# Attention loop retimed: look-ahead, split and evacuation delays, and the context-division staging buffers

A Trainium2 kernel in raw Bass, reviewed for correctness before it was run.

## The reference

~~~python
import numpy as np
import jax
import jax.numpy as jnp
def _softmax(x, axis=-1):
    return jax.nn.softmax(x, axis=axis)
def _gelu(x):
    return jax.nn.gelu(x, approximate=True)
def _silu(x):
    return jax.nn.silu(x)
def _sigmoid(x):
    return jax.nn.sigmoid(x)
def _layernorm(x, axis=-1, eps=1e-05):
    m = jnp.mean(x, axis=axis, keepdims=True)
    v = jnp.var(x, axis=axis, keepdims=True)
    return (x - m) / jnp.sqrt(v + eps)
def _scatter_add(tgt, idx, src, axis=0):
    return tgt.at[idx].add(src)
def _segment_sum(src, seg, n):
    return jax.ops.segment_sum(src, seg, n)
kernel_name = 'mk_seq_preln_d1_jaxref_r4_43890f'
def setup_inputs(seed: int=0):
    np.random.seed(seed)
    _w = jnp.asarray
    def _L0_attn_setup():
        import jax, jax.numpy as jnp
        import numpy as np
        HEADS = 32
        key = jax.random.key(seed)
        ks = jax.random.split(key, 5)
        H = 1024
        B, S = (2, 512)
        w_scale = 1.0 / np.sqrt(H)
        return {'x': jax.random.normal(ks[0], (B, S, H), dtype=jnp.float32), 'attn_qkvw': jax.random.normal(ks[1], (H, 3 * H), dtype=jnp.float32) * w_scale, 'attn_qkvb': jax.random.normal(ks[2], (3 * H,), dtype=jnp.float32) * 0.02, 'attn_ow': jax.random.normal(ks[3], (H, H), dtype=jnp.float32) * w_scale, 'attn_ob': jax.random.normal(ks[4], (H,), dtype=jnp.float32) * 0.02}
    _L0_attn_in = _L0_attn_setup()
    def _L0_ffn_setup():
        import jax, jax.numpy as jnp
        import numpy as np
        D = 1024
        F = 2752
        B, S = (4, 512)
        key = jax.random.key(seed)
        k_x, k_g, k_u, k_d = jax.random.split(key, 4)
        scale = 0.02
        return {'x': jax.random.normal(k_x, (B, S, D), dtype=jnp.float32), 'W_gate': jax.random.normal(k_g, (F, D), dtype=jnp.float32) * scale, 'W_up': jax.random.normal(k_u, (F, D), dtype=jnp.float32) * scale, 'W_down': jax.random.normal(k_d, (D, F), dtype=jnp.float32) * scale}
    _L0_ffn_in = _L0_ffn_setup()
    _d = {'L0_attn_x': _L0_attn_in['x'], 'L0_attn_attn_qkvw': _L0_attn_in['attn_qkvw'], 'L0_attn_attn_qkvb': _L0_attn_in['attn_qkvb'], 'L0_attn_attn_ow': _L0_attn_in['attn_ow'], 'L0_attn_attn_ob': _L0_attn_in['attn_ob'], 'L0_ffn_W_gate': _L0_ffn_in['W_gate'], 'L0_ffn_W_up': _L0_ffn_in['W_up'], 'L0_ffn_W_down': _L0_ffn_in['W_down']}
    _x0 = _d['L0_attn_x']
    _d['L0_attn_x'] = jax.random.normal(jax.random.fold_in(jax.random.key(seed), 1), (2, 1024, 1024), dtype=_x0.dtype)
    del _x0
    return _d
def reference(L0_attn_x, L0_attn_attn_qkvw, L0_attn_attn_qkvb, L0_attn_attn_ow, L0_attn_attn_ob, L0_ffn_W_gate, L0_ffn_W_up, L0_ffn_W_down):
    def _L0_attn_ref(x, attn_qkvw, attn_qkvb, attn_ow, attn_ob):
        import jax, jax.numpy as jnp
        import numpy as np
        HEADS = 32
        B, S, H = x.shape
        hd = H // HEADS
        scale = 1.0 / np.sqrt(hd)
        qkv = x @ attn_qkvw + attn_qkvb
        qkv = qkv.reshape(B, S, 3, HEADS, hd)
        q = jnp.transpose(qkv[:, :, 0], (0, 2, 1, 3))
        k = jnp.transpose(qkv[:, :, 1], (0, 2, 1, 3))
        v = jnp.transpose(qkv[:, :, 2], (0, 2, 1, 3))
        scores = jnp.einsum('bhqd,bhkd->bhqk', q, k) * scale
        probs = jax.nn.softmax(scores, axis=-1)
        ctx = jnp.einsum('bhqk,bhkd->bhqd', probs, v)
        ctx = jnp.transpose(ctx, (0, 2, 1, 3)).reshape(B, S, H)
        return ctx @ attn_ow + attn_ob
    def _L0_ffn_ref(x, W_gate, W_up, W_down):
        import jax, jax.numpy as jnp
        import numpy as np
        D = 1024
        F = 2752
        B, S = (4, 512)
        out_shape = x.shape[:-1] + (W_down.shape[0],)
        xt = x.reshape(-1, x.shape[-1])
        up = xt @ W_up.T
        gate = jax.nn.silu(xt @ W_gate.T)
        y = gate * up @ W_down.T
        return y.reshape(out_shape)
    x = L0_attn_x
    x = x + _L0_attn_ref(_layernorm(x, axis=-1), L0_attn_attn_qkvw, L0_attn_attn_qkvb, L0_attn_attn_ow, L0_attn_attn_ob)
    x = x + _L0_ffn_ref(_layernorm(x, axis=-1), L0_ffn_W_gate, L0_ffn_W_up, L0_ffn_W_down)
    return x
_drawn_inputs = setup_inputs
def setup_inputs(seed=0):
    import zlib
    import numpy as np
    out = dict(_drawn_inputs(seed))
    spreads = {}
    factors = {'L0_attn_attn_qkvb': 2.756, 'L0_attn_attn_ob': 2.815}
    for name, (base, spread) in spreads.items():
        noise = np.random.default_rng([zlib.crc32(name.encode()), seed]).standard_normal(out[name].shape)
        drawn = base * np.exp(spread * noise) if base else spread * noise
        out[name] = jnp.asarray(drawn.astype(out[name].dtype))
    for name, factor in factors.items():
        out[name] = (out[name] * factor).astype(out[name].dtype)
    return out
~~~

## The kernel before

This version passed the check below.

~~~python
import concourse.bass as bass
from concourse import mybir
from contextlib import ExitStack
B, S, H, HEADS, HD, F = 2, 1024, 1024, 32, 32, 2752
P = 128
KT = H // P
TT = S // P
NF = (F + P - 1) // P
FL = F - (NF - 1) * P
GH = 8
NG = HEADS // GH
VW = 66
NPU = 5
LAG = 3
DIVIDE = 425
AHEAD = 12
EPS = 1e-5
SCALE = HD ** -0.5
def program(nc, x, wqkv, bqk, bv, wo, bo, wg, wu, wd, ident, out):
    f32, f32r = mybir.dt.float32, mybir.dt.float32r
    ALU, ACT, AX = mybir.AluOpType, mybir.ActivationFunctionType, mybir.AxisListType
    queues = {"pe": [], "act": [], "dve": [], "pool": [], "sp": []}
    ctx = ExitStack()
    class Sem:
        def __init__(self, name):
            self.sem, self.n = ctx.enter_context(nc.semaphore(name)), 0
    sems = {}
    def sem(name):
        if name not in sems:
            sems[name] = Sem(name)
        return sems[name]
    def do(eng, fn, s=None, by=1):
        if s is None:
            queues[eng].append(fn)
            return None
        c = sem(s)
        queues[eng].append(lambda e: fn(e).then_inc(c.sem, by))
        c.n += by
        return (s, c.n)
    waited = {}
    def wait(eng, *values):
        for v in values:
            if v is None or waited.get((eng, v[0]), 0) >= v[1]:
                continue
            waited[eng, v[0]] = v[1]
            c, n = sems[v[0]].sem, v[1]
            queues[eng].append(lambda e, c=c, n=n: e.wait_ge(c, n))
    def dma(dst, src, s, eng="sp"):
        dst, src = (a.bitcast(f32) if a.dtype == f32r else a for a in (dst, src))
        return do(eng, lambda e: e.dma_start(dst, src), s, 16)
    def last(*names):
        return [(k, sems[k].n) for k in names if k in sems and sems[k].n]
    class Phase:
        def __init__(self):
            self.stack = ExitStack()
        def sb(self, name, shape, dt=f32):
            return self.stack.enter_context(nc.sbuf_tensor(name, shape, dt))
    with ctx:
        ps = [ctx.enter_context(nc.psum_tensor(f"ps{i}", [P, 512], f32)) for i in range(8)]
        keep = Phase()
        ctx.enter_context(keep.stack)
        idt = keep.sb("idt", [P, P])
        bqk_c = keep.sb("bqk_c", [P, 2 * KT])
        bv_b = keep.sb("bv_b", [P, H])
        mv = keep.sb("mv", [P, TT, 2])
        st6 = keep.sb("st6", [P, TT, 12])
        rs = keep.sb("rs", [P, 5, TT])
        xh = keep.sb("xh", [P, KT, S], f32r)
        xl = keep.sb("xl", [P, KT, S], f32r)
        mx = keep.sb("mx", [P, 2, TT, 2])
        mm = keep.sb("mm", [P, 2, TT])
        zt = [keep.sb(f"zt{i}", [P, HD]) for i in range(2)]
        zone = -(-nc.sbuf_base // 32) * 32
        def at(name, kb, shape, dt=f32):
            return nc.alloc_sbuf_tensor_at(name, shape, dt, offset=zone + int(1024 * kb))
        wh = at("wh", 0, [P, 2, KT, 256], f32r)
        wl = at("wl", 16, [P, 2, KT, 256], f32r)
        wraw = at("wraw", 32, [P, KT, 256])
        stg = [at(f"stg{i}", 40 + 4 * i, [P, 2, 512], f32r) for i in range(2)]
        qst = [at(f"qst{i}", 48 + 8 * i, [98, S], f32r) for i in range(3)]
        kst = [at(f"kst{i}", 52 + 8 * i, [98, S], f32r) for i in range(3)]
        pu = [at(f"pu{i}", 72 + 4 * i, [P, 512]) for i in range(NPU)]
        pl = [at(f"pl{i}", 72 + 4 * i, [P, 512], f32r) for i in range(NPU)]
        ph = [at(f"ph{i}", 74 + 4 * i, [P, 512], f32r) for i in range(NPU)]
        uu = [at(f"uu{i}", 92 + 4 * i, [65, S]) for i in range(2)]
        vtmp = [at(f"vtmp{i}", 100 + i, [P, 256]) for i in range(2)]
        mh = at("mh", 102, [TT, 2, P], f32r)
        ml = at("ml", 103, [TT, 2, P], f32r)
        vt = [at(f"vt{i}", (104, 120.5)[i], [P, TT, GH, VW], f32r) for i in range(2)]
        ln_x = [at(f"ln_x{i}", 80 + 4 * i, [P, H]) for i in range(4)]
        ln_n = [at(f"ln_n{i}", 40 + 4 * i, [P, H]) for i in range(2)]
        oh = [at(f"oh{i}", (0, 8, 80, 88)[i], [P, KT, 256], f32r) for i in range(4)]
        ol = [at(f"ol{i}", (16, 24, 96, 104)[i], [P, KT, 256], f32r) for i in range(4)]
        oraw = at("oraw", 32, [P, KT, 256])
        ca2, cb2, cr2 = ([at(f"{n}{i}", (40, 112)[i] + k, [P, 512]) for i in range(2)] for n, k in (("ca", 0), ("cb", 2), ("cr", 4)))
        y = at("y", 48, [P, TT, H])
        nn = [at(f"nn{i}", (112, 116, 120, 124, 128, 132, 32, 36)[i], [P, H]) for i in range(TT)]
        bo_b = at("bo_b", 132, [P, H])
        gh = [at(f"gh{i}", 8 * i, [P, KT, P], f32r) for i in range(3)]
        gl = [at(f"gl{i}", 8 * i + 4, [P, KT, P], f32r) for i in range(3)]
        graw = [at(f"graw{i}", 24 + 4 * i, [P, KT, P]) for i in range(2)]
        draw = at("draw", 32, [P, H])
        sg = [at(f"sg{i}", 40 + 2 * i, [P, 512]) for i in range(2)]
        hf = [at(f"hf{i}", 44 + 2 * i, [P, 512]) for i in range(2)]
        hh = [at(f"hh{i}", (96, 104, 80, 88)[i], [P, S], f32r) for i in range(4)]
        hl = [at(f"hl{i}", (100, 108, 84, 92)[i], [P, S], f32r) for i in range(4)]
        dh = [at(f"dh{i}", 112 + 8 * i, [P, H], f32r) for i in range(3)]
        dl = [at(f"dl{i}", 116 + 8 * i, [P, H], f32r) for i in range(3)]
        q_d = nc.dram_tensor("q_d", (B, HEADS, 96, S), f32, kind="Internal").ap()
        k_d = nc.dram_tensor("k_d", (B, HEADS, 96, S), f32, kind="Internal").ap()
        c_d = nc.dram_tensor("c_d", (B, 2, H, S), f32, kind="Internal").ap()
        z_d = nc.dram_tensor("z_d", (B, HEADS, S), f32, kind="Internal").ap()
        r_d = nc.dram_tensor("r_d", (B, HEADS, S), f32, kind="Internal").ap()
        dma(idt[:, :], ident, "d_const")
        dma(bqk_c[:, :], bqk, "d_const")
        const = dma(bv_b[:, :], bv.partition_broadcast(P), "d_const")
        def mm3(dst, ah, al, bh, bl, n, i, tag=None):
            for j, (l, r) in enumerate(((ah, bh), (al, bh), (ah, bl))):
                last = i == n - 1 and j == 2
                t = do("pe", lambda e, l=l, r=r, j=j, last=last: e.matmul(dst, l, r, start=(i == 0 and j == 0), stop=last),
                       tag if last else None)
            return t
        def normalise(tiles, src, dst, ready, free):
            a0, a1 = tiles[0], tiles[-1] + 1
            for t in tiles:
                wait("dve", *ready[t])
                for j in range(2):
                    a = do("dve", lambda e, t=t, j=j: e.bn_stats(st6[:, t, 6 * j:6 * j + 6], src(t)[:, 512 * j:512 * j + 512]), "v_st")
            wait("dve", a)
            for t in tiles:
                a = do("dve", lambda e, t=t: e.bn_aggr(mv[:, t, :], st6[:, t, :]), "v_st")
            wait("dve", a)
            v, s, r, u, q = (rs[:, i, a0:a1] for i in range(5))
            a = do("dve", lambda e: e.tensor_scalar(v, mv[:, a0:a1, 1], EPS, None, ALU.add), "v_var")
            wait("act", a)
            b = do("act", lambda e: e.activation(s, v, ACT.Sqrt), "a_sd")
            wait("dve", b)
            c = do("dve", lambda e: e.reciprocal(r, s), "v_st")
            wait("dve", c)
            c = do("dve", lambda e: e.tensor_tensor(u, r, r, ALU.mult), "v_st")
            wait("dve", c)
            c = do("dve", lambda e: e.tensor_tensor(u, u, v, ALU.mult), "v_st")
            wait("dve", c)
            c = do("dve", lambda e: e.tensor_scalar(u, u, -0.5, 1.5, ALU.mult, ALU.add), "v_st")
            wait("dve", c)
            c = do("dve", lambda e: e.tensor_tensor(q, r, u, ALU.mult), "v_st")
            wait("dve", c)
            done = {}
            for t in tiles:
                wait("dve", *free(t))
                done[t] = do("dve", lambda e, t=t: e.tensor_scalar(dst(t)[:, :], src(t), mv[:, t, 0:1], rs[:, 4, t:t + 1],
                                                                   ALU.subtract, ALU.mult), "v_n")
            return done
        def transposed(t, src, ready, bank_free, x_free):
            for g in range(2):
                n = 2 * (t % 2) + g
                bk = ps[n]
                wait("pe", ready, const, bank_free[n])
                for k in range(4):
                    a = do("pe", lambda e, k=k, g=g, bk=bk: e.transpose(
                        bk[:, P * k:P * k + P], src[:, P * (4 * g + k):P * (4 * g + k) + P], idt[:, :]), "p_tr" if k == 3 else None)
                wait("act", a, *x_free)
                pv = bk[:, :].rearrange("p (k c) -> p k c", k=4)
                oh_, ol_ = (z[:, 4 * g:4 * g + 4, P * t:P * t + P] for z in (xh, xl))
                c = do("act", lambda e, o=oh_, pv=pv: e.activation(o, pv, ACT.Copy), "a_xh")
                wait("dve", c, *x_free)
                bank_free[n] = c = do("dve", lambda e, o=ol_, o2=oh_, pv=pv: e.tensor_tensor(o, pv, o2, ALU.subtract), "v_xl")
            return a, c
        def first_norm(b):
            mem = last("p_y")
            loads, tr, nd = {}, {}, {}
            def load(t):
                wait("sp", *mem, nd.get(t - 4))
                loads[t] = dma(ln_x[t % 4][:, :], x[b, P * t:P * t + P, :], f"d_x{t}")
            for t in range(4):
                load(t)
            yield
            small = last("a_sg", "v_h", "a_hh", "v_hl")
            xfree = last("p_g")
            bank_free = {n: None for n in range(4)}
            for t0 in range(0, TT, 2):
                tiles = [t0, t0 + 1]
                nd.update(normalise(tiles, lambda t: ln_x[t % 4][:, :], lambda t: ln_n[t % 2], {t: [loads[t]] for t in tiles},
                                    lambda t: [tr.get(t - 2)] + small))
                if t0 == 0:
                    yield
                    wait("pe", *small)
                for t in tiles:
                    if t + 4 < TT:
                        load(t + 4)
                    tr[t], c = transposed(t, ln_n[t % 2], nd[t], bank_free, xfree)
                    yield c
        def attention(b, norm):
            deferred = []
            def defer(units, fn):
                deferred.append([units, fn])
            def due():
                for d in deferred:
                    d[0] -= 1
                for d in [d for d in deferred if d[0] <= 0]:
                    deferred.remove(d)
                    d[1]()
            def settled(ready, key):
                while key not in ready:
                    due()
                return ready[key]
            weights_free = last("p_g", "v_gl", "a_gh", "g_dl")
            units = [(g, what) for g in range(NG) for what in (2, 0, 1)]
            w_ready, w_done = {}, {}
            raw_free = [None]
            def load_unit(i):
                g, what = units[i]
                slot = i % 2
                if i:
                    settled(w_ready, i - 1)
                wait("sp", raw_free[0], *weights_free)
                d = dma(wraw[:, :, :], wqkv[what, g], "d_w")
                def part(n):
                    z = slice(2 * n, 2 * n + 2)
                    wait("pool", d, w_done.get(i - 2), *weights_free)
                    a = do("pool", lambda e: e.tensor_scalar(wh[:, slot, z], wraw[:, z, :], 1.0, 0.0, ALU.mult, ALU.add), "g_wh")
                    def low():
                        wait("dve", a, w_done.get(i - 2))
                        b = do("dve", lambda e: e.tensor_tensor(wl[:, slot, z], wraw[:, z, :], wh[:, slot, z], ALU.subtract), "v_wl")
                        if n == 3:
                            raw_free[0] = w_ready[i] = b
                    defer(2, low)
                for n in range(4):
                    defer(5 + n, lambda n=n: part(n))
            nload = [0]
            def loaded(i):
                while nload[0] <= min(i, len(units) - 1):
                    load_unit(nload[0])
                    nload[0] += 1
            bank_free, nbank = {0: None, 1: None}, [0]
            stg_free, nstg = [None, None], [0]
            qk_ready = {}
            v_ready = {}
            v_free = {}
            def bg_bank():
                n = nbank[0] % 2
                nbank[0] += 1
                return n, ps[6 + n]
            def v_group(g):
                i = 3 * g
                loaded(i + 1)
                vv = vt[g % 2]
                wait("pe", settled(w_ready, i))
                for t in range(TT):
                    nb, bgb = bg_bank()
                    wait("pe", settled(bank_free, nb), x_ready.get(t))
                    for k in range(KT):
                        z = slice(P * t, P * t + P)
                        a = mm3(bgb[:, 0:256], xh[:, k, z], xl[:, k, z], wh[:, i % 2, k, :], wl[:, i % 2, k, :], KT, k, "p_v")
                        yield 1.5
                    evacuate_v(g, t, a, nb, bgb)
                w_done[i] = a
                loaded(i + 2)
            vtmp_free, nv = [None, None], [0]
            def evacuate_v(g, t, a, nb, bgb):
                n = nv[0] % 2
                nv[0] += 1
                src = vtmp[n][:, :].rearrange("p (h d) -> p h d", d=HD)
                hi, lo = vt[g % 2][:, t, :, 0:HD], vt[g % 2][:, t, :, HD:2 * HD]
                bank_free.pop(nb, None)
                def biased():
                    wait("dve", a, vtmp_free[n], const, *tail_free)
                    bank_free[nb] = c = do("dve", lambda e: e.tensor_tensor(
                        vtmp[n][:, :], bgb[:, 0:256], bv_b[:, 256 * g:256 * g + 256], ALU.add), "v_v")
                    defer(1, lambda: high(c))
                def high(c):
                    wait("act", c, v_free.get(g - 2), *tail_free)
                    c = do("act", lambda e: e.activation(hi, src, ACT.Copy), "a_vh")
                    defer(1, lambda: low(c))
                def low(c):
                    wait("dve", c, v_free.get(g - 2))
                    vtmp_free[n] = c = do("dve", lambda e: e.tensor_tensor(lo, src, hi, ALU.subtract), "v_vl")
                    if t == TT - 1:
                        v_ready[g] = c
                defer(1, biased)
            def qk_chunk(c, what):
                i = 3 * (c // 2) + 1 + what
                loaded(i)
                wait("pe", settled(w_ready, i))
                cols = slice(P * (c % 2), P * (c % 2) + P)
                for half in range(2):
                    z = slice(512 * half, 512 * half + 512)
                    nb, bgb = bg_bank()
                    wait("pe", settled(bank_free, nb))
                    for k in range(KT):
                        a = mm3(bgb[:, :], wh[:, i % 2, k, cols], wl[:, i % 2, k, cols], xh[:, k, z], xl[:, k, z], KT, k, "p_qk")
                        yield 3
                    evacuate_qk(c, what, half, a, nb, bgb)
                if c % 2:
                    w_done[i] = a
                    loaded(i + 2)
            def evacuate_qk(c, what, half, a, nb, bgb):
                z = slice(512 * half, 512 * half + 512)
                sl = nstg[0] % 2
                nstg[0] += 1
                bias = bqk_c[:, KT * what + c:KT * what + c + 1]
                bank_free.pop(nb, None)
                def high():
                    wait("act", a, stg_free[sl], const, *last("p_tr"))
                    d = do("act", lambda e: e.activation(stg[sl][:, 0, :], bgb[:, :], ACT.Identity, bias=bias), "a_qh")
                    defer(1, lambda: low(d))
                def low(d):
                    wait("dve", d, stg_free[sl])
                    bank_free[nb] = d = do("dve", lambda e: e.scalar_tensor_tensor(
                        stg[sl][:, 1, :], bgb[:, :], bias, stg[sl][:, 0, :], ALU.add, ALU.subtract), "v_ql")
                    wait("sp", d)
                    dst, three = (q_d, (0, 0, 1)) if what == 0 else (k_d, (0, 1, 0))
                    for r, part in enumerate(three):
                        for h in range(4 * c, 4 * c + 4):
                            o = HD * (h - 4 * c)
                            d = dma(dst[b, h, HD * r:HD * r + HD, z], stg[sl][o:o + HD, part, :], f"d_stg{sl}")
                    stg_free[sl] = d
                    qk_ready.setdefault(c, []).append(d)
                defer(1, high)
            def background():
                for c in range(1, KT):
                    if c % 2 == 0:
                        yield from v_group(c // 2)
                    yield from qk_chunk(c, 0)
                    yield from qk_chunk(c, 1)
            st_done, stack_ready, m_ready = {}, {}, {}
            st_free, a_free, pv_free = [None] * 2, [None] * 2, [None] * 2
            p_free = [None] * NPU
            u_free = [None] * 2
            seen = {"a": 0, "st": 0}
            ones = []
            def load_stack(j):
                if j >= HEADS:
                    return
                while len(qk_ready.get(j // 4, ())) < 4:
                    due()
                wait("sp", *qk_ready[j // 4], st_done.get(j - 3))
                dma(qst[j % 3][0:96, :], q_d[b, j], f"d_st{j % 3}")
                stack_ready[j] = dma(kst[j % 3][0:96, :], k_d[b, j], f"d_st{j % 3}")
            def scores(j, t, half):
                wait("pe", stack_ready[j])
                if True:
                    n = seen["a"] % 2
                    seen["a"] += 1
                    bk = ps[2 + n]
                    wait("pe", a_free[n])
                    a = do("pe", lambda e, half=half, bk=bk: e.matmul(
                        bk[:, :], qst[j % 3][0:96, P * t:P * t + P], kst[j % 3][0:96, 512 * half:512 * half + 512],
                        start=True, stop=True), "p_a")
                    wait("dve", a)
                    a_free[n] = do("dve", lambda e, half=half, bk=bk: e.reduce_max(mx[:, j % 2, t, half:half + 1], bk[:, :], AX.X), "v_mx")
                if t == TT - 1 and half == 1:
                    wait("dve", a_free[0], a_free[1])
                    a = do("dve", lambda e: e.reduce_max(mm[:, j % 2, :], mx[:, j % 2, :, :], AX.X), "v_mm")
                    defer(2, lambda: maximum_to_rows(j, a))
            def maximum_to_rows(j, a):
                n = seen["a"] % 2
                seen["a"] += 1
                bk = ps[2 + n]
                wait("pe", a, a_free[n])
                a = do("pe", lambda e: e.transpose(bk[0:TT, 0:P], mm[:, j % 2, :], idt[:, :]), "p_m")
                def split():
                    wait("dve", a, m_ready.get(j - 2))
                    c = do("dve", lambda e: e.tensor_copy(mh[:, j % 2, :], bk[0:TT, 0:P]), "v_mh")
                    wait("dve", c)
                    a_free[n] = c = do("dve", lambda e: e.tensor_tensor(ml[:, j % 2, :], bk[0:TT, 0:P], mh[:, j % 2, :], ALU.subtract), "v_ml")
                    wait("sp", c)
                    dma(qst[j % 3][96:97, :], mh[:, j % 2, :], f"d_m{j % 2}")
                    m_ready[j] = dma(qst[j % 3][97:98, :], ml[:, j % 2, :], f"d_m{j % 2}")
                defer(1, split)
            pend = []
            def probs(j, t, half):
                if t == 0:
                    wait("pe", settled(m_ready, j), *ones)
                if True:
                    n = seen["st"]
                    seen["st"] += 1
                    bk, sl = ps[n % 2], n % NPU
                    wait("pe", st_free[n % 2])
                    a = do("pe", lambda e, half=half, bk=bk: e.matmul(
                        bk[:, :], kst[j % 3][:, P * t:P * t + P], qst[j % 3][:, 512 * half:512 * half + 512],
                        start=True, stop=True), "p_st")
                    st_done[j] = a
                    wait("act", a, p_free[sl])
                    e1 = do("act", lambda e, sl=sl, bk=bk: e.activation(pu[sl][:, :], bk[:, :], ACT.Exp, scale=SCALE), "a_p")
                    st_free[n % 2] = e2 = do("act", lambda e, sl=sl, bk=bk: e.activation(ph[sl][:, :], bk[:, :], ACT.Exp, scale=SCALE), "a_ph")
                    rest.append((j, t, half, sl, n, e2))
            rest = []
            def remainder(j, t, half, sl, n, e2):
                if True:
                    eng = "pool" if n % 16 in POOL_PL else "dve"
                    wait(eng, e2, p_free[sl])
                    d = do(eng, lambda e, sl=sl: e.tensor_tensor(pl[sl][:, :], pu[sl][:, :], ph[sl][:, :], ALU.subtract),
                           "g_pl" if eng == "pool" else "v_pl")
                    pend.append((j, t, half, sl, e2, d))
            def context(j, t, half, sl, ready_h, ready_l):
                g = j // GH
                bk = ps[4 + half]
                vv = vt[g % 2][:, t, j % GH, 0:65]
                if t == 0:
                    wait("pe", pv_free[half], settled(v_ready, g))
                wait("pe", ready_h)
                do("pe", lambda e: e.matmul(bk[0:65, :], vv, ph[sl][:, :], start=(t == 0), stop=False))
                wait("pe", ready_l)
                a = do("pe", lambda e: e.matmul(bk[0:65, :], vv, pl[sl][:, :], start=False, stop=(t == TT - 1)), "p_pv")
                p_free[sl] = a
                if t == TT - 1:
                    if j % GH == GH - 1:
                        v_free[g] = a
                    n = j % 2
                    def evacuate():
                        wait("act", a, u_free[n])
                        pv_free[half] = c = do("act", lambda e: e.activation(
                            uu[n][:, 512 * half:512 * half + 512], bk[0:65, :], ACT.Copy), "a_u")
                        if half == 1:
                            wait("sp", c)
                            dma(c_d[b, 0, HD * j:HD * j + HD, :], uu[n][0:HD, :], f"d_u{n}")
                            dma(c_d[b, 1, HD * j:HD * j + HD, :], uu[n][HD:2 * HD, :], f"d_u{n}")
                            u_free[n] = dma(z_d[b, j:j + 1, :], uu[n][64:65, :], f"d_u{n}")
                            if j % 4 == 3:
                                sums.append((j // 4, u_free[0], u_free[1]))
                    defer(1, evacuate)
            sums, inverse_ready, c_ready = [], {}, {}
            zt_free, c_free = [None, None], [None, None]
            wo_free, wo_ready = [None], {}
            def inverse(c, *stored):
                n = c % 2
                flat = lambda d: d[b, 4 * c:4 * c + 4, :].rearrange("h (a n) -> (h a) n", n=HD)
                wait("sp", *stored, zt_free[n])
                d = dma(zt[n][:, :], flat(z_d), f"d_z{n}")
                def divide():
                    wait("dve", d)
                    a = do("dve", lambda e: e.reciprocal(zt[n][:, :], zt[n][:, :]), "v_r")
                    wait("sp", a)
                    zt_free[n] = inverse_ready[c] = dma(flat(r_d), zt[n][:, :], f"d_r{n}")
                defer(3, divide)
            def divided(c, half, eng, n=0):
                settled(inverse_ready, c)
                ca, cb, cr = ca2[n], cb2[n], cr2[n]
                z, q = slice(P * c, P * c + P), slice(512 * half, 512 * half + 512)
                wait("sp", c_free[n], inverse_ready[c], *last("d_stg0", "d_stg1", "d_u0", "d_u1"), *(last("p_pv", "v_vl") if n else []))
                dma(ca[:, :], c_d[b, 0, z, q], f"d_c{n}")
                dma(cb[:, :], c_d[b, 1, z, q], f"d_c{n}")
                for i in range(4):
                    d = dma(cr[HD * i:HD * i + HD, :], r_d[b, 4 * c + i, q].partition_broadcast(HD), f"d_c{n}")
                taken = last("p_qk", "p_v")
                def work():
                    wait(eng, d)
                    a = do(eng, lambda e: e.tensor_tensor(ca[:, :], ca[:, :], cb[:, :], ALU.add), "g_c")
                    wait(eng, a)
                    a = do(eng, lambda e: e.tensor_tensor(ca[:, :], ca[:, :], cr[:, :], ALU.mult), "g_c")
                    defer(2, lambda: high(a))
                def high(a):
                    wait("act", a, *taken)
                    a = do("act", lambda e: e.activation(xh[:, c, q], ca[:, :], ACT.Copy), "a_ch")
                    defer(1, lambda: low(a))
                def low(a):
                    wait("dve", a, *taken)
                    c_free[n] = c_ready[c, half] = do("dve", lambda e: e.tensor_tensor(
                        xl[:, c, q], ca[:, :], xh[:, c, q], ALU.subtract), "v_cl")
                defer(3, work)
            def load_wo(i, eng, *free):
                wait("sp", wo_free[0], *free)
                d = dma(oraw[:, :, :], wo[i], "d_o")
                def part(n):
                    z = slice(2 * n, 2 * n + 2)
                    wait(eng, d, *free)
                    if eng == "pool":
                        a = do("pool", lambda e: e.tensor_scalar(oh[i][:, z], oraw[:, z, :], 1.0, 0.0, ALU.mult, ALU.add), "g_oh")
                    else:
                        a = do("act", lambda e: e.activation(oh[i][:, z], oraw[:, z, :], ACT.Copy), "a_oh")
                    def low():
                        wait("dve", a, *free)
                        o = do("dve", lambda e: e.tensor_tensor(ol[i][:, z], oraw[:, z, :], oh[i][:, z], ALU.subtract), "v_ol")
                        if n == 3:
                            wo_free[0] = wo_ready[i] = o
                    defer(2, low)
                for n in range(4):
                    defer(5 + n, lambda n=n: part(n))
            def run(gen):
                for _ in gen:
                    due()
            x_ready = {}
            loaded(0)
            tail_free = last("p_y", "v_y")
            wait("pe", *tail_free)
            first_v = v_group(0)
            for t in range(TT):
                x_ready[t] = next(norm)
                for _ in range(KT if t else 0):
                    next(first_v, None)
                    due()
            run(first_v)
            wait("pe", *last("v_xl"))
            run(qk_chunk(0, 0))
            run(qk_chunk(0, 1))
            while len(qk_ready.get(0, ())) < 4:
                due()
            mem = last("d_out", "v_y", "p_y", "v_n")
            wait("dve", *mem)
            for i in range(3):
                ones.append(do("dve", lambda e, i=i: e.memset(kst[i][96:98, :].bitcast(f32), -1.0), "v_one"))
            for i in range(2):
                ones.append(do("dve", lambda e, i=i: e.memset(vt[i][:, :, :, 64:65].bitcast(f32), 1.0), "v_one"))
            wait("sp", *mem)
            wait("act", *mem)
            wait("pool", *mem)
            wait("pe", *last("v_xl"))
            load_stack(0)
            load_stack(1)
            marks = [(0, 96), (48, 288), (80, 384), (112, 576), (144, 672), (176, 864), (208, 960)]
            def target(s):
                for (s0, w0), (s1, w1) in zip(marks, marks[1:]):
                    if s <= s1:
                        return w0 + (w1 - w0) * (s - s0) / (s1 - s0)
                return 1e9
            bg, spent = background(), 0
            def fill(s):
                nonlocal spent
                while spent < target(s) + 4:
                    w = next(bg, None)
                    if w is None:
                        break
                    spent += w
            for i in range(2 * AHEAD):
                scores(i // 16, i // 2 % TT, i % 2)
                due()
                while spent < 4 * (i + 1):
                    spent += next(bg)
            for u in range(2 * HEADS * TT):
                j, t, half = u // 16, u // 2 % TT, u % 2
                if u % 16 == 0:
                    load_stack(j + 2)
                if sums and u % 4 == 2:
                    inverse(*sums.pop(0))
                if u >= DIVIDE and (u - DIVIDE) % 6 == 0 and (u - DIVIDE) // 6 < 14:
                    n = (u - DIVIDE) // 6
                    divided(n // 2, n % 2, "pool")
                if u in (DIVIDE, DIVIDE + 30):
                    load_wo(int(u > DIVIDE), "pool", *last("p_qk", "p_v", "v_wl"))
                probs(j, t, half)
                if len(rest) > 1:
                    remainder(*rest.pop(0))
                n = u + 2 * AHEAD
                if n < 2 * HEADS * TT:
                    scores(n // 16, n // 2 % TT, n % 2)
                due()
                if len(pend) > LAG:
                    context(*pend.pop(0))
                fill((u + 1) / 2)
            while rest:
                remainder(*rest.pop(0))
            while pend:
                context(*pend.pop(0))
                due()
            while deferred:
                due()
            inverse(*sums.pop(0))
            for half in range(2):
                divided(KT - 1, half, "dve", half)
            for half in range(2):
                settled(c_ready, (KT - 1, half))
            return c_ready, wo_ready, load_wo, settled
        def project(b, gone, c_ready, wo_ready, load_wo, settled):
            wait("sp", *gone)
            settled(wo_ready, 1)
            load_wo(2, "act", *gone)
            xd = [dma(y[:, t, :], x[b, P * t:P * t + P, :], f"d_x{t}") for t in range(TT)]
            bod = dma(bo_b[:, :], bo.partition_broadcast(P), "d_bo")
            settled(wo_ready, 2)
            load_wo(3, "act", *gone)
            settled(wo_ready, 3)
            ybo = []
            for t in range(TT):
                wait("pool", xd[t], bod)
                ybo.append(do("pool", lambda e, t=t: e.tensor_tensor(y[:, t, :], y[:, t, :], bo_b[:, :], ALU.add), "g_y"))
            bank_free = [None] * 8
            wait("pe", *last("a_ph", "a_p", "v_mx", "v_ml", "a_u", "v_v", "v_ql"))
            yd, nd, half_done = {}, {}, {}
            for half in range(2):
                for ts in ((0, 1, 2, 3), (4, 5, 6, 7)):
                    for cs in (range(KT - 1), (KT - 1,)):
                        for t in ts:
                            bk = ps[t]
                            q = slice(P * t, P * t + P)
                            wait("pe", bank_free[t], wo_ready[2 * half], wo_ready[2 * half + 1])
                            for c in cs:
                                wait("pe", c_ready[c, t // 4])
                                for n in range(2):
                                    z = slice(256 * n, 256 * n + 256)
                                    for j, (l, r) in enumerate(((xh, oh), (xl, oh), (xh, ol))):
                                        end = c == KT - 1 and j == 2
                                        a = do("pe", lambda e, l=l, r=r, c=c, n=n, j=j, end=end, q=q, z=z, bk=bk, half=half: e.matmul(
                                            bk[:, z], l[:, c, q], r[2 * half + n][:, c, :], start=(c == 0 and j == 0 and n == 0),
                                            stop=end, skip_group_check=True), "p_o" if end and n == 1 else None)
                            if c == KT - 1:
                                wait("dve", a, ybo[t])
                                z = slice(512 * half, 512 * half + 512)
                                bank_free[t] = yd[t, half] = do("dve", lambda e, t=t, z=z, bk=bk: e.tensor_tensor(
                                    y[:, t, z], bk[:, :], y[:, t, z], ALU.add), "v_y")
                                if half == 1 and t % 2 == 1:
                                    tiles = [t - 1, t]
                                    nd.update(normalise(tiles, lambda t: y[:, t, :], lambda t: nn[t],
                                                        {t: [yd[t, 0], yd[t, 1]] for t in tiles}, lambda t: last("g_y", "v_ol")))
                half_done[half] = a
            return nd, half_done, bank_free
        def ffn(b, nd, half_done, o_free, before_last):
            width = [P] * (NF - 1) + [FL]
            graw_free, gready, gfree = [None] * 2, {}, {}
            draw_free, dready, dfree = [None], {}, {}
            def load_gu(i):
                if i >= 2 * NF:
                    return
                f, w = divmod(i, 2)[0], width[i // 2]
                src = (wg, wu)[i % 2]
                r, sl = graw[i % 2], i % 3
                wait("sp", graw_free[i % 2], half_done[0])
                a = dma(r[:, :, :], src[f], f"d_g{i % 2}")
                wait("act", a, gfree.get(i - 3), half_done[0])
                a = do("act", lambda e: e.activation(gh[sl][:, :, :], r[:, :, :], ACT.Copy), "a_gh")
                wait("dve", a, gfree.get(i - 3))
                graw_free[i % 2] = gready[i] = do("dve", lambda e: e.tensor_tensor(gl[sl][:, :, :], r[:, :, :], gh[sl][:, :, :], ALU.subtract), "v_gl")
            def load_d(f):
                if f >= NF:
                    return
                sl, w = f % 3, width[f]
                wait("sp", draw_free[0], *n_gone)
                a = dma(draw[0:w, :], wd[P * f:P * f + w, :], "d_d")
                wait("pool", a, dfree.get(f - 3))
                a = do("pool", lambda e: e.tensor_scalar(dh[sl][0:w, :], draw[0:w, :], 1.0, 0.0, ALU.mult, ALU.add), "g_dh")
                wait("pool", a)
                draw_free[0] = dready[f] = do("pool", lambda e: e.tensor_tensor(dl[sl][0:w, :], draw[0:w, :], dh[sl][0:w, :], ALU.subtract), "g_dl")
            hready, hfree = {}, {}
            sg_free, hf_free = [None] * 2, [None] * 2
            ny = [0]
            ysum = {}
            def gate_up(f):
                w = width[f]
                for what in range(2):
                    i = 2 * f + what
                    wait("pe", gready[i])
                    for half in range(2):
                        z = slice(512 * half, 512 * half + 512)
                        bk = ps[2 * what + half]
                        wait("pe", gfree_b[2 * what + half])
                        if f == 0:
                            wait("pe", *x_ready[4 * half:4 * half + 4])
                        for k in range(KT):
                            a = mm3(bk[0:w, :], gh[i % 3][:, k, 0:w], gl[i % 3][:, k, 0:w], xh[:, k, z], xl[:, k, z], KT, k, "p_g")
                        if what == 0:
                            wait("act", a, sg_free[half])
                            gfree_b[half] = sgd[half] = do("act", lambda e, half=half, bk=bk: e.activation(
                                sg[half][0:w, :], bk[0:w, :], ACT.Silu), "a_sg")
                        else:
                            wait("dve", a, sgd[half], hf_free[half])
                            gfree_b[2 + half] = sg_free[half] = c = do("dve", lambda e, half=half, bk=bk: e.tensor_tensor(
                                hf[half][0:w, :], bk[0:w, :], sg[half][0:w, :], ALU.mult), "v_h")
                            wait("act", c, hfree.get(f - 4))
                            c = do("act", lambda e, half=half, z=z: e.activation(hh[f % 4][0:w, z], hf[half][0:w, :], ACT.Copy), "a_hh")
                            wait("dve", c, hfree.get(f - 4))
                            hf_free[half] = c = do("dve", lambda e, half=half, z=z: e.tensor_tensor(
                                hl[f % 4][0:w, z], hf[half][0:w, :], hh[f % 4][0:w, z], ALU.subtract), "v_hl")
                            hready.setdefault(f, []).append(c)
                    gfree[i] = a
            def down(fs):
                for t in range(TT):
                    for half in range(2):
                        n = ny[0] % 4
                        ny[0] += 1
                        bk = ps[4 + n]
                        z = slice(512 * half, 512 * half + 512)
                        q = slice(P * t, P * t + P)
                        wait("pe", yfree[n])
                        for i, f in enumerate(fs):
                            w = width[f]
                            wait("pe", *hready[f], dready[f])
                            a = mm3(bk[:, :], hh[f % 4][0:w, q], hl[f % 4][0:w, q], dh[f % 3][0:w, z], dl[f % 3][0:w, z], len(fs), i, "p_y")
                        wait("dve", a, ysum.get((t, half)))
                        ysum[t, half] = yfree[n] = do("dve", lambda e, t=t, z=z, bk=bk: e.tensor_tensor(y[:, t, z], bk[:, :], y[:, t, z], ALU.add), "v_y")
                    if fs[-1] == NF - 1:
                        wait("sp", yfree[n], ysum[t, 0])
                        dma(out[b, P * t:P * t + P, :], y[:, t, :], "d_out")
                for f in fs:
                    hfree[f] = dfree[f] = a
            sgd = [None] * 2
            groups = [[f, f + 1] for f in range(0, NF, 2)]
            for i in range(3):
                load_gu(i)
            bank_free = dict(enumerate(o_free[:4]))
            x_ready = []
            for t in range(TT):
                x_ready.append(transposed(t, nn[t], nd[t], bank_free, [half_done[1]])[1])
            gfree_b = [bank_free[n] for n in range(4)]
            yfree = o_free[4:]
            n_gone = last("p_tr")
            load_d(0)
            load_d(1)
            todo = []
            for f in range(NF):
                gate_up(f)
                if f == NF - 1:
                    before_last()
                load_gu(2 * f + 3)
                load_gu(2 * f + 4)
                if todo and f % 2 == 0:
                    fs = todo.pop(0)
                    down(fs)
                    if f == NF - 2:
                        before_last()
                    load_d(fs[-1] + 1)
                    load_d(fs[-1] + 2)
                if f % 2 == 1:
                    todo.append(groups[f // 2])
            for fs in todo:
                down(fs)
        norm = first_norm(0)
        next(norm)
        next(norm)
        for b in range(B):
            got = attention(b, norm)
            gone = last("p_pv", "p_st", "p_a", "p_m", "a_u", "a_p", "a_ph", "v_pl", "g_pl", "v_mx", "v_mm", "v_ml", "d_m0", "d_m1", "d_u0", "d_u1",
                        "v_vl", "d_st0", "d_st1", "d_st2")
            nd, half_done, o_free = project(b, gone, *got)
            norm = first_norm(b + 1) if b + 1 < B else iter(())
            ffn(b, nd, half_done, o_free, lambda: next(norm, None))
        wait("sp", *last(*sems))
        block = ctx.enter_context(nc.Block())
        def play(name):
            def body(e):
                for fn in queues[name]:
                    fn(e)
            return body
        block.tensor(play("pe"))
        block.scalar(play("act"))
        block.vector(play("dve"))
        block.gpsimd(play("pool"))
        block.sync(play("sp"))
POOL_PL = (1, 4, 7, 10, 13)
def kernel(L0_attn_x, L0_attn_attn_qkvw, L0_attn_attn_qkvb, L0_attn_attn_ow, L0_attn_attn_ob,
           L0_ffn_W_gate, L0_ffn_W_up, L0_ffn_W_down):
    import numpy as np
    import concourse.bacc as bacc
    from concourse.bass_utils import run_bass_kernel_spmd
    c = np.ascontiguousarray
    qkvb = np.asarray(L0_attn_attn_qkvb)
    def rows_first(w):
        pad = np.zeros((NF * P, H), w.dtype)
        pad[:F] = w
        return c(pad.reshape(NF, P, KT, P).transpose(0, 3, 2, 1))
    arrays = {
        "x": c(np.asarray(L0_attn_x)),
        "wqkv": c(np.asarray(L0_attn_attn_qkvw).reshape(KT, P, 3, NG, 256).transpose(2, 3, 1, 0, 4)),
        "bqk": c(qkvb[:2 * H].reshape(2 * KT, P).T),
        "bv": c(qkvb[2 * H:]),
        "wo": c(np.asarray(L0_attn_attn_ow).reshape(KT, P, 4, 256).transpose(2, 1, 0, 3)),
        "bo": c(np.asarray(L0_attn_attn_ob)),
        "wg": rows_first(np.asarray(L0_ffn_W_gate)),
        "wu": rows_first(np.asarray(L0_ffn_W_up)),
        "wd": c(np.asarray(L0_ffn_W_down).T),
        "ident": np.eye(P, dtype=np.float32),
    }
    nc = bacc.Bacc("TRN2", target_bir_lowering=False, num_devices=1)
    args = [nc.dram_tensor(f"in_{n}", a.shape, mybir.dt.from_np(a.dtype), kind="ExternalInput").ap() for n, a in arrays.items()]
    args.append(nc.dram_tensor("out_0", (B, S, H), mybir.dt.float32, kind="ExternalOutput").ap())
    program(nc, *args)
    r = run_bass_kernel_spmd(nc, [{f"in_{n}": a for n, a in arrays.items()}], core_ids=[0])
    return r.results[0]["out_0"]
~~~

## The change

The change retunes the attention loop of a hand-synchronised pre-LN transformer layer. Row-maximum splitting and context evacuation are queued at once, the score look-ahead drops from 12 to 11 pairs, and the softmax-division steps are spread over more loop units. Division of finished context chunks on Pool now alternates between two staging slots. The second slot lies in the V buffer of head group 2 and waits only for that group's last context matmul. Three `if True:` wrappers are also removed.

~~~diff
--- before.py
+++ after.py
@@ -11,10 +11,10 @@
 NG = HEADS // GH
 VW = 66
 NPU = 5
 LAG = 3
-DIVIDE = 425
-AHEAD = 12
+DIVIDE = 420
+AHEAD = 11
 EPS = 1e-5
 SCALE = HD ** -0.5
 def program(nc, x, wqkv, bqk, bv, wo, bo, wg, wu, wd, ident, out):
     f32, f32r = mybir.dt.float32, mybir.dt.float32r
@@ -338,18 +338,17 @@
                 dma(qst[j % 3][0:96, :], q_d[b, j], f"d_st{j % 3}")
                 stack_ready[j] = dma(kst[j % 3][0:96, :], k_d[b, j], f"d_st{j % 3}")
             def scores(j, t, half):
                 wait("pe", stack_ready[j])
-                if True:
-                    n = seen["a"] % 2
-                    seen["a"] += 1
-                    bk = ps[2 + n]
-                    wait("pe", a_free[n])
-                    a = do("pe", lambda e, half=half, bk=bk: e.matmul(
-                        bk[:, :], qst[j % 3][0:96, P * t:P * t + P], kst[j % 3][0:96, 512 * half:512 * half + 512],
-                        start=True, stop=True), "p_a")
-                    wait("dve", a)
-                    a_free[n] = do("dve", lambda e, half=half, bk=bk: e.reduce_max(mx[:, j % 2, t, half:half + 1], bk[:, :], AX.X), "v_mx")
+                n = seen["a"] % 2
+                seen["a"] += 1
+                bk = ps[2 + n]
+                wait("pe", a_free[n])
+                a = do("pe", lambda e, half=half, bk=bk: e.matmul(
+                    bk[:, :], qst[j % 3][0:96, P * t:P * t + P], kst[j % 3][0:96, 512 * half:512 * half + 512],
+                    start=True, stop=True), "p_a")
+                wait("dve", a)
+                a_free[n] = do("dve", lambda e, half=half, bk=bk: e.reduce_max(mx[:, j % 2, t, half:half + 1], bk[:, :], AX.X), "v_mx")
                 if t == TT - 1 and half == 1:
                     wait("dve", a_free[0], a_free[1])
                     a = do("dve", lambda e: e.reduce_max(mm[:, j % 2, :], mx[:, j % 2, :, :], AX.X), "v_mm")
                     defer(2, lambda: maximum_to_rows(j, a))
@@ -366,34 +365,32 @@
                     a_free[n] = c = do("dve", lambda e: e.tensor_tensor(ml[:, j % 2, :], bk[0:TT, 0:P], mh[:, j % 2, :], ALU.subtract), "v_ml")
                     wait("sp", c)
                     dma(qst[j % 3][96:97, :], mh[:, j % 2, :], f"d_m{j % 2}")
                     m_ready[j] = dma(qst[j % 3][97:98, :], ml[:, j % 2, :], f"d_m{j % 2}")
-                defer(1, split)
+                split()
             pend = []
             def probs(j, t, half):
                 if t == 0:
                     wait("pe", settled(m_ready, j), *ones)
-                if True:
-                    n = seen["st"]
-                    seen["st"] += 1
-                    bk, sl = ps[n % 2], n % NPU
-                    wait("pe", st_free[n % 2])
-                    a = do("pe", lambda e, half=half, bk=bk: e.matmul(
-                        bk[:, :], kst[j % 3][:, P * t:P * t + P], qst[j % 3][:, 512 * half:512 * half + 512],
-                        start=True, stop=True), "p_st")
-                    st_done[j] = a
-                    wait("act", a, p_free[sl])
-                    e1 = do("act", lambda e, sl=sl, bk=bk: e.activation(pu[sl][:, :], bk[:, :], ACT.Exp, scale=SCALE), "a_p")
-                    st_free[n % 2] = e2 = do("act", lambda e, sl=sl, bk=bk: e.activation(ph[sl][:, :], bk[:, :], ACT.Exp, scale=SCALE), "a_ph")
-                    rest.append((j, t, half, sl, n, e2))
+                n = seen["st"]
+                seen["st"] += 1
+                bk, sl = ps[n % 2], n % NPU
+                wait("pe", st_free[n % 2])
+                a = do("pe", lambda e, half=half, bk=bk: e.matmul(
+                    bk[:, :], kst[j % 3][:, P * t:P * t + P], qst[j % 3][:, 512 * half:512 * half + 512],
+                    start=True, stop=True), "p_st")
+                st_done[j] = a
+                wait("act", a, p_free[sl])
+                e1 = do("act", lambda e, sl=sl, bk=bk: e.activation(pu[sl][:, :], bk[:, :], ACT.Exp, scale=SCALE), "a_p")
+                st_free[n % 2] = e2 = do("act", lambda e, sl=sl, bk=bk: e.activation(ph[sl][:, :], bk[:, :], ACT.Exp, scale=SCALE), "a_ph")
+                rest.append((j, t, half, sl, n, e2))
             rest = []
             def remainder(j, t, half, sl, n, e2):
-                if True:
-                    eng = "pool" if n % 16 in POOL_PL else "dve"
-                    wait(eng, e2, p_free[sl])
-                    d = do(eng, lambda e, sl=sl: e.tensor_tensor(pl[sl][:, :], pu[sl][:, :], ph[sl][:, :], ALU.subtract),
-                           "g_pl" if eng == "pool" else "v_pl")
-                    pend.append((j, t, half, sl, e2, d))
+                eng = "pool" if n % 16 in POOL_PL else "dve"
+                wait(eng, e2, p_free[sl])
+                d = do(eng, lambda e, sl=sl: e.tensor_tensor(pl[sl][:, :], pu[sl][:, :], ph[sl][:, :], ALU.subtract),
+                       "g_pl" if eng == "pool" else "v_pl")
+                pend.append((j, t, half, sl, e2, d))
             def context(j, t, half, sl, ready_h, ready_l):
                 g = j // GH
                 bk = ps[4 + half]
                 vv = vt[g % 2][:, t, j % GH, 0:65]
@@ -418,9 +415,9 @@
                             dma(c_d[b, 1, HD * j:HD * j + HD, :], uu[n][HD:2 * HD, :], f"d_u{n}")
                             u_free[n] = dma(z_d[b, j:j + 1, :], uu[n][64:65, :], f"d_u{n}")
                             if j % 4 == 3:
                                 sums.append((j // 4, u_free[0], u_free[1]))
-                    defer(1, evacuate)
+                    evacuate()
             sums, inverse_ready, c_ready = [], {}, {}
             zt_free, c_free = [None, None], [None, None]
             wo_free, wo_ready = [None], {}
             def inverse(c, *stored):
@@ -432,14 +429,14 @@
                     wait("dve", d)
                     a = do("dve", lambda e: e.reciprocal(zt[n][:, :], zt[n][:, :]), "v_r")
                     wait("sp", a)
                     zt_free[n] = inverse_ready[c] = dma(flat(r_d), zt[n][:, :], f"d_r{n}")
-                defer(3, divide)
+                defer(6, divide)
             def divided(c, half, eng, n=0):
                 settled(inverse_ready, c)
                 ca, cb, cr = ca2[n], cb2[n], cr2[n]
                 z, q = slice(P * c, P * c + P), slice(512 * half, 512 * half + 512)
-                wait("sp", c_free[n], inverse_ready[c], *last("d_stg0", "d_stg1", "d_u0", "d_u1"), *(last("p_pv", "v_vl") if n else []))
+                wait("sp", c_free[n], inverse_ready[c], *last("d_stg0", "d_stg1", "d_u0", "d_u1"), v_free[NG - 2] if n else None)
                 dma(ca[:, :], c_d[b, 0, z, q], f"d_c{n}")
                 dma(cb[:, :], c_d[b, 1, z, q], f"d_c{n}")
                 for i in range(4):
                     d = dma(cr[HD * i:HD * i + HD, :], r_d[b, 4 * c + i, q].partition_broadcast(HD), f"d_c{n}")
@@ -448,18 +445,18 @@
                     wait(eng, d)
                     a = do(eng, lambda e: e.tensor_tensor(ca[:, :], ca[:, :], cb[:, :], ALU.add), "g_c")
                     wait(eng, a)
                     a = do(eng, lambda e: e.tensor_tensor(ca[:, :], ca[:, :], cr[:, :], ALU.mult), "g_c")
-                    defer(2, lambda: high(a))
+                    defer(3, lambda: high(a))
                 def high(a):
                     wait("act", a, *taken)
                     a = do("act", lambda e: e.activation(xh[:, c, q], ca[:, :], ACT.Copy), "a_ch")
                     defer(1, lambda: low(a))
                 def low(a):
                     wait("dve", a, *taken)
                     c_free[n] = c_ready[c, half] = do("dve", lambda e: e.tensor_tensor(
                         xl[:, c, q], ca[:, :], xh[:, c, q], ALU.subtract), "v_cl")
-                defer(3, work)
+                defer(5, work)
             def load_wo(i, eng, *free):
                 wait("sp", wo_free[0], *free)
                 d = dma(oraw[:, :, :], wo[i], "d_o")
                 def part(n):
@@ -534,9 +531,9 @@
                 if sums and u % 4 == 2:
                     inverse(*sums.pop(0))
                 if u >= DIVIDE and (u - DIVIDE) % 6 == 0 and (u - DIVIDE) // 6 < 14:
                     n = (u - DIVIDE) // 6
-                    divided(n // 2, n % 2, "pool")
+                    divided(n // 2, n % 2, "pool", n % 2)
                 if u in (DIVIDE, DIVIDE + 30):
                     load_wo(int(u > DIVIDE), "pool", *last("p_qk", "p_v", "v_wl"))
                 probs(j, t, half)
                 if len(rest) > 1:
~~~

## The check

The check is the build for the chip, then a run in the instruction-level simulator with its race detector on. The run must end, and the outputs must be finite and agree with the reference within bounds. The ways it can end:

A. it passes
B. a data race: two accesses to the same memory (SBUF, PSUM or DRAM) that nothing orders, a PSUM bank conflict among them
C. a semaphore race: a wait that different increments can meet, or an increment or clear that is not ordered with a wait and can change what the wait sees
D. deadlock or hang: instructions wait on each other for ever, whether the build finds the cycle, the simulator stops, or the run times out
E. NaN or inf turns up in an output or on the way
F. wrong values: finite, but they differ from the reference by more than the check allows
G. a read of memory that was never written or still holds another tile's data, or an access out of bounds
H. the build refuses the kernel: no space, an operand or instruction that the hardware rules do not allow, or a check of the builder such as low-precision accumulation
I. the chip stops the program with an error

## The review, before the run

**Second division slot, `ca2[1]`, `cb2[1]`, `cr2[1]` (least trust).**
- They lie at 112–118 KB. `vt[0]` covers 104–120.5 KB and `vt[1]` starts at 120.5, so of these two slot 1 overlaps only `vt[0]`, which holds groups 0 and 2.
- Group 2's last reader is context (23, 7, 1), unit 383. A context is queued four units after its `probs`, at u=387. The first slot-1 call is at u=426, so `v_free[NG - 2]` exists and holds the half-1 value of `p_pv`.
- PE completes in order, so that count covers every group-2 matmul.
- The dropped `v_vl` wait is implied. PE passed `settled(v_ready, g)`, DVE's `low` waited for ACT's `a_vh`, and PE waited for `*ones`.
- Group 3 writes only `vt[1]`. For batch 1 the ones column is written again by memset.

**Slot reuse.**
- Calls come every 6 units, so each slot repeats every 12. A call at u=420 runs `work` at 424, `high` at 427 and `low` at 428. `c_free[0]` is therefore set before u=432; slot 1 goes 426, 434, 438.
- `c_free` is a `v_cl` value that follows ACT's read, which follows Pool's reads, so the next DMA is ordered after all of them.
- The last Pool call, (6,1) at 498, finishes at 506. The tail calls for c=7 find both `c_free` entries set.

**DIVIDE = 420 against the background work.**
- Slot 0 overlaps `stg`, `wh`/`wl` are replaced by `oh`/`ol`, and `xh` is overwritten, so projections must be fully queued first.
- Background cost is 3·96 + 14·48 = 960. At u=412, target+4 is 959.5; at u=413 it is 961, so the generator ends there.
- The final `high` runs at 414. `low` and its store DMAs run at 415. `last("d_stg0", "d_stg1", ...)`, `taken` and the `load_wo` waits at 420 therefore see final counts.
- `load_wo(1)` at 450 comes after `wo_free[0]`, set at about 429.

**AHEAD = 11.**
- The prologue queues scores 0–21 and the loop queues u+22, which covers all 512.
- The furthest head is j+2, loaded at u=16j. `load_stack` waits for `st_done[j-1]`, queued at 16j−1.
- The last score of head j is at 16j−7 and its maximum at 16j−6, before `probs(j,0,0)` at 16j.
- The prologue leaves background cost at 90 instead of 96, and the fill at u=0 catches up. V group 2 starts near u=160 (`v_free[0]` is set near 131). Group 3 starts near 286 (`v_free[1]` near 259). Neither `.get` returns None.

**Immediate `split()`.** `a_free[n]` is set before any later score can take that bank. DVE waits for `p_m` and the earlier `m_ready`. SP waits for `v_ml` before its `d_m` DMAs, and rows 96–97 of the query slot are free because `load_stack(j)` already waited. Rewriting `mm` follows DVE's wait on `p_m`.

**Immediate `evacuate()`.** ACT waits for `p_pv` and `u_free[n]`. `pv_free[half]` is set before the next head's t=0 context. `sums` is filled at u≡3 mod 4 and consumed three units later. At the end it holds only chunk 7, so `inverse(*sums.pop(0))` takes the right one.

**`divide` delayed to 6.** Chunk 6 is inverted at u=454 and divided at 459, and is needed at 492. `zt` repeats every 64 units.

**Semaphores.**
- `g_c` is raised by Pool and, for chunk 7, by DVE. DVE's `low` for (6,1) waited for ACT, which waited for Pool's last count, so the DVE increments come after.
- `d_c1` has six DMAs in flight and is awaited at its full count. The next set is issued only after `c_free[1]`.

**Deadlock.** Every wait names an increment already queued, so the queue order is a valid execution order. The `settled` loops all have a pending producer, and `due()` is never nested.

**Shapes and numerics.** Closures survive the removal of `if True:`. Operands, dtypes and arithmetic are unchanged; only buffer addresses and order differ.

Chances: A 93%, B 3%, C 1%, D 1%, E 0.3%, F 1%, G 0.4%, H 0.2%, I 0.1%.

Forecast: A.

## The result

The version passed the check.

## An earlier try

An earlier version of this change failed with a data race:

~~~text
RaceCondition: Single-core race (core 0)
WRITE(ca0_98) without proper synchronization with prior op WRITE(ca0_98) that updates d_c0 to 16, but this WRITE only waited on d_c0 >= 0. Both are SDMA packets (numbered per (queue, engine) ring, over the whole run, in the order their producers registered them): prior is packets on HWDGE queue of SP (qSPDynamicHW) engines 0,1,2,3,4,5,6,7,8,9,10,11,12,13,14,15 (#609 on engine 0); current is packets on HWDGE queue of SP (qSPDynamicHW) engines 0,1,2,3,4,5,6,7,8,9,10,11,12,13,14,15 (#616 on engine 0): same ring (engine 0), but no packet from #609 up to (not including) #616 carries DMB or WB, and  [cut]
Prior Instruction I-35645 :  SP DMACopy wait:S[d_u1]>=624 out=[dt.float32@ca0_98_set:[[512, 128], [1, 512]]] in=[dt.float32@c_d_set:[[1024, 128], [1, 512]]] queue=qSPDynamicHW mode=Copy oob_is_err=True cce_op=AluOpType.bypass single_packet=False ant_dge_precooked=True  update:S[d_c0]+=16
[cut]
~~~

From that version to this one:

~~~diff
--- before.py
+++ after.py
@@ -435,7 +435,7 @@
                 settled(inverse_ready, c)
                 ca, cb, cr = ca2[n], cb2[n], cr2[n]
                 z, q = slice(P * c, P * c + P), slice(512 * half, 512 * half + 512)
-                wait("sp", c_free[n], inverse_ready[c], *last("d_stg0", "d_stg1", "d_u0", "d_u1"), *(last("p_pv", "v_vl") if n else []))
+                wait("sp", c_free[n], inverse_ready[c], *last("d_stg0", "d_stg1", "d_u0", "d_u1"), v_free[NG - 2] if n else None)
                 dma(ca[:, :], c_d[b, 0, z, q], f"d_c{n}")
                 dma(cb[:, :], c_d[b, 1, z, q], f"d_c{n}")
                 for i in range(4):
@@ -532,7 +532,7 @@
                     inverse(*sums.pop(0))
                 if u >= DIVIDE and (u - DIVIDE) % 6 == 0 and (u - DIVIDE) // 6 < 14:
                     n = (u - DIVIDE) // 6
-                    divided(n // 2, n % 2, "pool")
+                    divided(n // 2, n % 2, "pool", n % 2)
                 if u in (DIVIDE, DIVIDE + 30):
                     load_wo(int(u > DIVIDE), "pool", *last("p_qk", "p_v", "v_wl"))
                 probs(j, t, half)
~~~

## Which parts matter

Each of these was run through the same check:

- the change without its part at lines 342 to 370 (from `if True:`) of the kernel before: passed the check
- the change without its part at lines 375 to 422 (from `if True:`) of the kernel before: passed the check
- the change without its part at lines 441 to 452 (from `wait("sp", c_free[n], inverse_ready[c], *last("d_stg0", "d_stg1", "d_u`) of the kernel before: passed the check

## Why

**Division slots.** This place decides the result. `divided` reads `c_free[n]` when it is called, and only `low` sets it. A call at u comes before that unit's `due()`. So `defer(5, work)` fires at u+4, `defer(3, lambda: high(a))` at u+7, and `low` at u+8. Calls come every 6 units.

With every call on slot 0, the call at 426 reads `c_free[0]` as `None`, because it is first set at 428. Nothing then holds the new loads into `ca0` behind the earlier ones. The earlier try failed in this way: the second write "only waited on d_c0 >= 0". The prior write's wait `S[d_u1]>=624` fits the call at 420 of the first batch. Each odd head adds 48, and heads 1 to 25 make 13 × 48.

The passing version calls `divided(n // 2, n % 2, "pool", n % 2)`. Each slot then repeats every 12 units, and `low` at u+8 comes first. Its `v_cl` value follows ACT's read, which follows Pool's, so it also covers `cb` and `cr`. The kernel before had delays 3, 2 and 1, which put `low` at u+5, so a single slot was enough there.

The try and the passing version differ in two lines. The wait line is the same for n = 0, the only slot of the racing calls. The run that restored the old wait line, with `high` back at 2, also passed. The slot argument is therefore what removed the race.

**Slot 1 over `vt[0]`.** `vt[0]` takes 8·8·66·4 bytes, 16.5 KB from 104, so 112–118 touches it and not `vt[1]`. Its last reader is context (23, 7, 1), queued at u=387, and `v_free[NG - 2]` holds that value. The first slot-1 call is at 426. The `d_u0`/`d_u1` waits already cover heads 24 and 25, evacuated after group 2, so by the code the new wait is implied. The kernel without it was not run.

**DIVIDE = 420.** Background cost is 288 + 672 = 960, and the generator ends in `fill` at u=413. The last `evacuate_qk` then queues `high` at 414 and its `d_stg` DMAs at 415. Slot 0 lies over `stg`, so a start at 414 or 415 would take `last("d_stg0", ...)` too early, since the call comes before that unit's `due()` (not run). The first call now comes five units after those DMAs are queued.

**AHEAD = 11.** The last score of head j is queued at u=16j−7 and its maximum goes to rows at 16j−6, ahead of `probs` at 16j. Head j+2 is first scored at 16j+10, after `load_stack(j + 2)` at 16j.

**`split()` and `evacuate()` at once.** DVE still waits for `p_m`, and ACT for `p_pv` and `u_free[n]`. Each of the two deferrals was restored in a run of its own and both runs passed, so neither immediate form, taken alone, is needed for the pass. The `if True:` wrappers were removed without effect on the closures.

**`defer(6, divide)`.** Chunk 6 is inverted from u=454, its reciprocal is queued at 459, and it is needed at 492. `settled(inverse_ready, c)` guards a late one.

**Not settled.** No run isolates DIVIDE, AHEAD, `defer(6, divide)` or `defer(5, work)`. Their safety rests on the counts above and on the pass of the whole.

## On a chip

The pass gives no time on a chip, so whether the retiming helps is open. The Trainium skill's SBUF page says a Vector instruction with two SBUF inputs contends with a GpSimd instruction that reads SBUF, and the Pool division runs beside such DVE subtractions. How the f32r products round on a chip is not settled by anything shown.

## The review in hindsight

The forecast was right. The step that decided it was the count under slot reuse: "A call at u=420 runs `work` at 424, `high` at 427 and `low` at 428", set against a reuse distance of 12. The earlier try confirms the same count from the other side, since with one slot the call at 426 comes before 428. The review did not say that the longer delays make the second slot necessary.

One detail is wrong and harmless. "`zt` repeats every 64 units" gives the spacing of chunks; with `n = c % 2` each `zt` slot repeats every 128. The review's argument that the dropped `v_vl` wait is implied holds. The run with the old wait line restored shows only that the wider wait passes too.

## What to carry to other kernels

When a wait is taken from a variable that a deferred step fills in later, count the trip at which it is filled against the trip at which the buffer comes round again. A longer delay can turn the wait into `None`, or into an older trip's value, without touching the wait line. If the delay reaches the reuse distance, shorten it or add slots and count again. For a new slot, check what else lives at its addresses, and who reads or writes them before and after.
